# A change to a kernel

A Trainium2 kernel in raw Bass. Each change is traced through the code before it is run; then its result is given, and at the end why.

## The inputs

From the reference program:

~~~python
kernel_name = 'mk_macaron_d1_jaxref_r8_b293f8'
~~~

The reference program's inputs, by name, type and shape:

~~~text
L0_attn_x: float32 [2, 2048, 128]
L0_attn_rope_cos: float32 [508, 4]
L0_attn_rope_sin: float32 [508, 4]
L0_attn_wq: float32 [128, 128]
L0_attn_wk: float32 [128, 128]
L0_attn_wv: float32 [128, 128]
L0_attn_wo: float32 [128, 128]
L0_attn_q_norm_w: float32 [8]
L0_attn_k_norm_w: float32 [8]
L0_ffn_gate_w: float32 [8, 128]
L0_ffn_w_gate: float32 [8, 128, 176]
L0_ffn_w_up: float32 [8, 128, 176]
L0_ffn_w_down: float32 [8, 176, 128]
L0_ffn_sw_gate: float32 [128, 176]
L0_ffn_sw_up: float32 [128, 176]
L0_ffn_sw_down: float32 [176, 128]
L0_ffn_shared_gate_w: float32 [1, 128]
~~~

## The kernel

This version passes the check below. Parts that the changes do not touch are left out, as marked.

~~~python
from contextlib import ExitStack
# ... lines 2 to 7 stand in the diff
AX = mybir.AxisListType
P = 128
D = 128
BATCH, SEQ = 2, 2048
T = BATCH * SEQ
NT = T // P
BLK = 512
NB = T // BLK
# ... lines 16 to 21 stand in the diff
HEADS, HD = 16, 8
HD1 = HD + 1
BH = BATCH * HEADS
PATCH = 508
KT = SEQ // P
LN_EPS, RMS_EPS = 1e-5, 1e-6
BUFS = 3
PROBS = 4
PRIME = 1
PAIRS = [(0, 0), (0, 1), (0, 2), (1, 0), (1, 1), (2, 0)]
# ... lines 32 to 37 stand in the diff
def build(nc, x_in, rope_cos, rope_sin, wq, wk, wv, wo, q_norm_w, k_norm_w, gate_w, w_gate, w_up,
          w_down, sw_gate, sw_up, sw_down, shared_gate_w, c_ident, c_expert_rows, c_head_rows,
          c_dim_rows, c_pair_rows, c_head_mean, c_swap, c_rank, out):
    x_dram = x_in.rearrange("b (n p) d -> p (b n) d", p=P)
    out_dram = out.rearrange("b (n p) d -> p (b n) d", p=P)
    q_rows = nc.dram_tensor("q_rows", (BH, KR, SEQ), BF16).ap()
    k_rows = nc.dram_tensor("k_rows", (BH, KR, SEQ), BF16).ap()
    o_rows = nc.dram_tensor("o_rows", (BH, HD, SEQ), F32).ap()
    den_rows = nc.dram_tensor("den_rows", (BH, 1, SEQ), F32).ap()
    nc.disable_value_cache = True
    with ExitStack() as ctx:
        def sb(name, shape, dt=F32):
            return ctx.enter_context(nc.sbuf_tensor(name, shape, dt))
        def sem(name):
# ... lines 52 to 61 stand in the diff
        head_rows = sb("head_rows", [HEADS, P])
# ... lines 63 to 108 stand in the diff
        rows32 = tb("ld_rows32", [3 * (E + 1), CH * P])
        dim_rows = tb("ld_dim_rows", [HD, P])
        pair_rows = tb("ld_pair_rows", [HD // 2, 2, P])
        raw_nw = tb("ld_nw", [HD, 2])
        first_turned = P - (PATCH - (TPB - 1) * P)
        block = tmp.enter_context(nc.Block())
        @block.sync
        def _(sp):
            sp.dma_start(ident[:], g["c_ident"]).then_inc(consts, 16)
            for i, w in enumerate(("wq", "wk", "wv", "wo")):
# ... lines 119 to 126 left out
            sp.wait_ge(filled, 2)
            for i, t in enumerate(("rope_cos", "rope_sin")):
                head = P - first_turned
                sp.dma_start(raw_rope[first_turned:P, i, 0, :], g[t][0:head, :]).then_inc(consts, 16)
# ... lines 131 to 158 stand in the diff
            for i in range(4):
                pe.transpose(ps[:, i, 0:D], raw[:, i, :], ident[:]).then_inc(turned, 1)
            pe.transpose(ps[:, 4, 0:E + 1], raw_gate[:], ident[0:E + 1, 0:E + 1]).then_inc(turned, 1)
            pe.matmul(ps[:, 5, 0:2], dim_rows[:], raw_nw[:], start=True, stop=True).then_inc(turned, 1)
            for i in range(2):
# ... lines 164 to 277 stand in the diff
    exped = sem(tag + "_exped")
    split = sem(tag + "_split")
    turned = sem(tag + "_turned")
    kept = sem(tag + "_kept")
    NE = E + 1
    with ExitStack() as tmp:
        def tb(name, shape, dt=F32):
            return tmp.enter_context(nc.sbuf_tensor(f"{tag}_{name}", shape, dt))
        ex = tb("ex", [P, NT, E])
        ex9 = tb("ex9", [P, NT, 1])
        prob = tb("prob", [P, NT, E])
        key = tb("key", [P, NT, E])
        first = tb("first", [P, NT, E])
        both = tb("both", [P, NT, E])
        rest = tb("rest", [P, NT, E])
# ... lines 293 to 295 left out
        parts = tb("parts", [P, NT, 3, NE], BF16)
        block = tmp.enter_context(nc.Block())
# ... lines 298 to 336 left out
        def _(act):
            act.activation(ex9[:], logits[:, :, E:NE], ACT.Exp, scale=-1.0).then_inc(exped, 1)
            act.wait_ge(shifted, 1)
            act.activation(ex[:], ex[:], ACT.Exp).then_inc(exped, 1)
            for b in range(NB):
                act.wait_ge(turned, b + 1)
                act.activation(combT[:, b * BLK:(b + 1) * BLK],
                               ps[0:3 * NE, b % 2, :].bitcast(BF16)[:, 0:BLK], ACT.Copy).then_inc(kept, 1)
        @block.tensor
        def _(pe):
            pe.wait_ge(split, 1)
            for b in range(NB):
                if b >= 2:
                    pe.wait_ge(kept, b - 1)
                for j in range(TPB):
# ... lines 352 to 444 stand in the diff
                q_head, k_head, vals = head_buffers
                for i in range(BUFS):
                    pool.memset(q_head[i][:], 0.0)
                    pool.memset(k_head[i][:], 1.0)
                    pool.memset(vals[i][:, :, HD:32], 0.0).then_inc(zeroed, 1)
                pool.wait_ge(zeroed, BUFS)
                for i in range(BUFS):
                    pool.memset(vals[i][:, :, HD:HD1], 1.0)
        if out_dram is not None:
            @block.sync
            def _(sp):
                with sp.Fori(0, NB) as blk:
                    sp.wait_ge(added, blk + 1 + PRIME)
                    sp.dma_start(out_dram[:, bass.ds(blk * TPB, TPB), :],
                                 x[:, bass.ds(blk * TPB, TPB), :]).then_inc(stored, 16)
                sp.wait_ge(stored, 16 * NB)
def qkv_phase(nc, sem, ps, xnT, weights, norm_w, head_mean, swap, rope, ident, v, q_rows, k_rows):
    projected = sem("qk_projected")
# ... lines 463 to 465 left out
    rooted = sem("qk_rooted")
    raised = sem("qk_raised")
    normed = sem("qk_normed")
# ... lines 469 to 478 left out
    SLOTS = {j: [n for n, pair in enumerate(PAIRS) if pair[0] == j] for j in range(3)}
    KSLOTS = {j: [n for n, pair in enumerate(PAIRS) if pair[1] == j] for j in range(3)}
    with ExitStack() as tmp:
        def tb(name, shape, dt=F32):
            return tmp.enter_context(nc.sbuf_tensor("qk_" + name, shape, dt))
# ... lines 484 to 486 left out
        rstd = tb("rstd", [P, 2, BLK])
        qn = tb("qn", [P, 2, BLK])
        rot = tb("rot", [P, 2, BLK])
        r1 = tb("r1", [P, 2, BLK])
        parts = tb("parts", [P, 2, 3, BLK], BF16)
        vT = tb("vT", [P, BLK])
        block = tmp.enter_context(nc.Block())
        N_ROPE = 2 * 3
        @block.tensor
        def _(pe):
            prime(pe, meaned, v_turned)
            with pe.Fori(0, BATCH) as b:
                for n in range(BPS):
                    blk = b * BPS + n
# ... lines 501 to 508 stand in the diff
                    pe.wait_ge(v_kept, blk + 1 + PRIME)
                    pe.wait_ge(v_done, blk + PRIME)
                    for j in range(TPB):
                        last = pe.transpose(ps[:, 5, j * P:(j + 1) * P], vT[:, j * P:(j + 1) * P], ident[:])
                    last.then_inc(v_turned, 1)
                    if n == BPS - 1:
                        for i in range(2):
                            pe.wait_ge(normed, blk * 2 + i + 1)
                            pe.matmul(ps[:, 6 + i, :], swap[:], qn[:, i, :], start=True, stop=True).then_inc(swapped, 1)
        @block.scalar
        def _(act):
# ... lines 520 to 575 left out
        def _(sp):
            prime(sp, stored)
            with sp.Fori(0, BATCH) as b:
                for n in range(BPS):
                    blk = b * BPS + n
                    for i, (rows, slots) in enumerate(((q_rows, SLOTS), (k_rows, KSLOTS))):
                        heads = rows[bass.ds(b * HEADS, HEADS), :, n * BLK:(n + 1) * BLK]
                        for j in range(3):
                            if j < 2:
                                sp.wait_ge((part0, part1)[j], blk * 2 + i + 1 + (PRIME if j == 0 else 0))
                            else:
                                sp.wait_ge(split, blk * 4 + 2 * i + 2)
# ... lines 588 to 594 stand in the diff
    TURNS = BH - AHEAD
    assert TURNS % BUFS == 0 and STEPS % BUFS == 1
    qk_loaded = [sem(f"at_qk_loaded{i}") for i in range(BUFS)]
# ... lines 598 to 603 left out
    scored = sem("at_scored")
    exped = sem("at_exped")
    weighed = sem("at_weighed")
    values_placed = sem("at_values_placed")
    sums_kept = sem("at_sums_kept")
# ... lines 609 to 618 stand in the diff
        mparts = tb("mparts", [P, MR, KT], BF16)
        mrows = tb("mrows", [MR * KT, P], BF16)
        sums = tb("sums", [P, BLK])
        block = tmp.enter_context(nc.Block())
        S, M, O, X = 0, 3, 6, 7
        @block.gpsimd
        def _(pool):
            def place(h, i):
                head = v[:].rearrange("p b h t d -> p (b h) t d")[:, h, :, :]
                pool.tensor_copy(vals[i][:, :, 0:HD], head).then_inc(values_placed, 1)
# ... lines 629 to 652 left out
            def turn(h, i):
                place_maxima(h + 1, (i + 1) % BUFS)
                sp.wait_ge(weighed, (h + 1) * KT + PRIME)
                load(h + BUFS, i)
                store_sums(h)
# ... lines 658 to 689 left out
            def turn(h, i, last=False):
                for g in range(1, KT):
                    if not (isinstance(h, int) and h == 0 and g < PROBS):
                        act.wait_ge(weighed, h * KT + max(g - PROBS, -1) + 1 + PRIME)
                    exps(h, i, g)
                    if g == LAG + 2 and not last:
                        keep_maxima(h + 1)
                if not last:
                    act.wait_ge(weighed, (h + 1) * KT - PROBS + 1 + PRIME)
                    exps(h + 1, i + 1, 0)
                keep_sums(h)
# ... lines 701 to 726 left out
            def weigh(h, i, g):
                pe.wait_ge(exped, h * STEPS + (g + 1) * CHUNKS)
                if g == 0:
                    pe.wait_ge(values_placed, h + 1)
                    pe.wait_ge(sums_kept, h + PRIME)
                for c in range(CHUNKS):
                    last = pe.matmul(ps[32 * c:32 * c + 32, O, :], vals[i][:, g, :], prob[:, g % PROBS, c, :],
                                     start=(g == 0), stop=(g == KT - 1), skip_group_check=True)
                last.then_inc(weighed, 1)
# ... lines 736 to 770 left out
        def _(dve):
            def maxima(h, i):
# ... lines 773 to 779 left out
                dve.wait_ge(max_step, at + 1)
                dve.wait_ge(max_turned, h + PRIME)
                dve.tensor_copy(mparts[:, 0, :], neg[:]).then_inc(max_step, 1)
                dve.wait_ge(max_step, at + 2)
                dve.tensor_tensor(res[:], neg[:], mparts[:, 0, :], ALU.subtract).then_inc(max_step, 1)
                dve.wait_ge(max_step, at + 3)
                dve.tensor_copy(mparts[:, 1, :], res[:]).then_inc(max_step, 1)
                dve.wait_ge(max_step, at + 4)
                dve.tensor_tensor(mparts[:, 2, :], res[:], mparts[:, 1, :], ALU.subtract).then_inc(max_step, 1)
            with dve.Fori(0, TURNS // BUFS) as it:
                for i in range(BUFS):
# ... lines 791 to 797 stand in the diff
    divided = sem("op_divided")
    projected = sem("op_projected")
    added = sem("op_added")
    with ExitStack() as tmp:
        def tb(name, shape):
            return tmp.enter_context(nc.sbuf_tensor("op_" + name, shape, F32))
        o = tb("o", [P, 2, BLK])
        den = tb("den", [HEADS, 2, BLK])
        inv = tb("inv", [HEADS, 2, BLK])
        oT = tb("oT", [P, 2, BLK])
        block = tmp.enter_context(nc.Block())
        @block.sync
        def _(sp):
            with sp.Fori(0, BATCH) as b:
                for n in range(BPS):
                    blk, i = b * BPS + n, n % 2
                    if n >= 2:
                        sp.wait_ge(divided, blk - 1 + PRIME)
                    else:
                        sp.wait_ge(divided, b * BPS + PRIME)
                    cols = slice(n * BLK, (n + 1) * BLK)
                    heads = bass.ds(b * HEADS, HEADS)
                    sp.dma_start(o[:, i, :], o_rows[heads, :, cols]).then_inc(loaded[i], 16)
                    sp.dma_start(den[:, i, :], den_rows[heads, :, cols]).then_inc(loaded[i], 16)
        @block.vector
        def _(dve):
            prime(dve, divided)
            with dve.Fori(0, BATCH) as b:
                for n in range(BPS):
                    blk, i = b * BPS + n, n % 2
                    dve.wait_ge(loaded[i], (b * (BPS // 2) + n // 2 + 1) * 32)
                    dve.reciprocal(inv[:, i, :], den[:, i, :]).then_inc(inverted, 1)
                    dve.wait_ge(spread, blk + 1)
                    dve.tensor_tensor(oT[:, i, :], o[:, i, :], ps[:, i, :], ALU.mult).then_inc(divided, 1)
# ... lines 832 to 837 stand in the diff
                for n in range(BPS):
                    blk, i = b * BPS + n, n % 2
                    pe.wait_ge(inverted, blk + 1)
                    pe.matmul(ps[:, i, :], head_rows[:], inv[:, i, :], start=True, stop=True).then_inc(spread, 1)
                    pe.wait_ge(divided, blk + 1 + PRIME)
                    for j in range(TPB):
                        last = pe.matmul(ps[:, 2 + i, j * D:(j + 1) * D], oT[:, i, j * P:(j + 1) * P], woT[:],
                                         start=True, stop=True)
                    last.then_inc(projected, 1)
# ... lines 847 to 868 left out
def kernel(**inputs):
# ... lines 870 to 875 left out
    for name in _INS:
        a = _np.ascontiguousarray(inputs[name])
        arrays[f"in_{name}_dram"] = a
        args.append(nc.dram_tensor(f"in_{name}_dram", a.shape, _mybir.dt.from_np(a.dtype), kind="ExternalInput").ap())
    for name, a in _constants().items():
        arrays[f"const_{name}_dram"] = a
        args.append(nc.dram_tensor(f"const_{name}_dram", a.shape, _mybir.dt.from_np(a.dtype), kind="ExternalInput").ap())
    args.append(nc.dram_tensor("out_0_dram", (BATCH, SEQ, D), F32, kind="ExternalOutput").ap())
# ... lines 884 to 886 left out
~~~

## The check

Each version is built for the chip and then run in the instruction-level simulator with its race detector on. The run must end, and the outputs must be finite and agree with the reference within bounds. A version can fail by a data race, a semaphore race, a deadlock, NaN or inf, wrong values, a read of memory that it has not written, or a refusal by the build. The simulator fills memory that was never written with NaN and refuses most reads of bytes that still belong to an earlier tile.

## Change 1, to the kernel above

~~~diff
--- before.py
+++ after.py
@@ -2,6 +2,7 @@
 import concourse.bass as bass
 from concourse import mybir
 F32 = mybir.dt.float32
+F32R = mybir.dt.float32r
 BF16 = mybir.dt.bfloat16
 ALU = mybir.AluOpType
 ACT = mybir.ActivationFunctionType
@@ -16,6 +17,7 @@
 TPB = BLK // P
 BPS = SEQ // BLK
 E = 8
+NE2 = -(-(E + 1) // 2) * 2
 I = 176
 R = (E + 1) * I
 CH = -(-R // P)
@@ -32,6 +34,8 @@
 KR = len(PAIRS) * HD
 MR = 3
 MROW = 96
+HI, LO = 0, 1
+PASSES = [(HI, HI), (HI, LO), (LO, HI)]
 def prime(eng, *sems):
     for s in sems:
         eng.sem_inc(s, PRIME)
@@ -52,10 +56,11 @@
             return ctx.enter_context(nc.semaphore(name))
         ps = ctx.enter_context(nc.psum_tensor("ps", [P, 8, BLK], F32))
         x = sb("x", [P, NT, D])
-        xnT = sb("xnT", [P, T])
-        wgate = sb("wgate", [P, CH * P])
-        wup = sb("wup", [P, CH * P])
-        wdown = sb("wdown", [P, CH, D])
+        stats = sb("stats", [P, NT, 6])
+        xnT = [sb("xnT" + part, [P, T], F32R) for part in ("_hi", "_lo")]
+        wgate = [sb("wgate" + part, [P, CH * P], F32R) for part in ("_hi", "_lo")]
+        wup = [sb("wup" + part, [P, CH * P], F32R) for part in ("_hi", "_lo")]
+        wdown = [sb("wdown" + part, [P, CH, D], F32R) for part in ("_hi", "_lo")]
         ident = sb("ident", [P, P])
         identb = sb("identb", [P, P], BF16)
         expert_rows = sb("expert_rows", [3 * (E + 1), CH * P], BF16)
@@ -63,46 +68,50 @@
         head_mean = sb("head_mean", [P, P])
         swap = sb("swap", [P, P])
         rank = sb("rank", [P, E])
-        gateT = sb("gateT", [P, E + 1])
-        wqT = sb("wqT", [P, D])
-        wkT = sb("wkT", [P, D])
-        wvT = sb("wvT", [P, D])
+        gateT = [sb("gateT" + part, [P, NE2], F32R) for part in ("_hi", "_lo")]
+        wqT = [sb("wqT" + part, [P, D], F32R) for part in ("_hi", "_lo")]
+        wkT = [sb("wkT" + part, [P, D], F32R) for part in ("_hi", "_lo")]
+        wvT = [sb("wvT" + part, [P, D], F32R) for part in ("_hi", "_lo")]
         woT = sb("woT", [P, D])
         norm_w = sb("norm_w", [P, 2])
         rope = sb("rope", [P, 2, BLK])
         logits = sb("logits", [P, NT, E + 1])
         combT = sb("combT", [3 * (E + 1), T], BF16)
         v = sb("v", [P, BATCH, HEADS, KT, HD])
-        work = sb("work", [P, max(CH, PROBS * BPS) * BLK])
         q_head = [sb(f"q_head{i}", [P, SEQ], BF16) for i in range(BUFS)]
         k_head = [sb(f"k_head{i}", [P, SEQ], BF16) for i in range(BUFS)]
         vals = [sb(f"vals{i}", [P, KT, 32]) for i in range(BUFS)]
         load_phase(nc, sem, sb, locals())
-        norm_phase(nc, sem, "n1", ps, x, xnT, ident, gateT, logits)
+        norm_phase(nc, sem, "n1", ps, x, stats, xnT, ident, gateT, logits)
         routing_phase(nc, sem, "r1", ps, logits, rank, identb, combT)
-        expert_phase(nc, sem, "e1", ps, x, xnT, wgate, wup, wdown, expert_rows, combT, ident, work,
-                     None, (q_head, k_head, vals))
-        norm_phase(nc, sem, "n2", ps, x, xnT, ident, None, None)
+        expert_phase(nc, sem, "e1", ps, x, xnT, wgate, wup, wdown, expert_rows, combT, ident,
+                     stats=stats, head_buffers=(q_head, k_head, vals))
+        norm_phase(nc, sem, "n2", ps, x, stats, xnT, ident)
         qkv_phase(nc, sem, ps, xnT, (wqT, wkT, wvT), norm_w, head_mean, swap, rope, ident, v,
                   q_rows, k_rows)
-        attention_phase(nc, sem, ps, v, identb, work, q_head, k_head, vals, q_rows, k_rows, o_rows,
+        attention_phase(nc, sem, ps, v, identb, q_head, k_head, vals, q_rows, k_rows, o_rows,
                         den_rows)
-        output_phase(nc, sem, ps, x, woT, head_rows, o_rows, den_rows)
-        norm_phase(nc, sem, "n3", ps, x, xnT, ident, gateT, logits)
+        output_phase(nc, sem, ps, x, stats, woT, head_rows, o_rows, den_rows)
+        norm_phase(nc, sem, "n3", ps, x, stats, xnT, ident, gateT, logits)
         routing_phase(nc, sem, "r3", ps, logits, rank, identb, combT)
-        expert_phase(nc, sem, "e3", ps, x, xnT, wgate, wup, wdown, expert_rows, combT, ident, work,
-                     out_dram)
+        expert_phase(nc, sem, "e3", ps, x, xnT, wgate, wup, wdown, expert_rows, combT, ident,
+                     out_dram=out_dram)
 def load_phase(nc, sem, sb, g):
     ps, ident = g["ps"], g["ident"]
     loaded = sem("ld_loaded")
+    x_loaded = [sem(f"ld_x_loaded{i}") for i in range(4)]
+    w_loaded = [sem("ld_" + w) for w in ("wgate", "wup", "wdown")]
+    rounded = sem("ld_rounded")
     consts = sem("ld_consts")
     filled = sem("ld_filled")
     turned = sem("ld_turned")
     copied = sem("ld_copied")
+    lows = sem("ld_lows")
     with ExitStack() as tmp:
         def tb(name, shape, dt=F32):
             return tmp.enter_context(nc.sbuf_tensor(name, shape, dt))
         raw = tb("ld_raw", [P, 4, D])
+        raw_w = [tb("ld_raw_" + w, [P, CH * P]) for w in ("wgate", "wup", "wdown")]
         raw_gate = tb("ld_gate", [E + 1, D])
         raw_rope = tb("ld_rope", [P, 2, TPB, HD // 2])
         ropeT = tb("ld_ropeT", [HD // 2, 2, BLK])
@@ -131,28 +140,36 @@
                 sp.dma_start(raw_rope[:, i, 1:TPB, :],
                              g[t][head:PATCH, :].rearrange("(n p) d -> p n d", p=P)).then_inc(consts, 16)
             sp.wait_ge(consts, 16 * 16)
-            sp.wait_ge(loaded, 16 * 15)
+            sp.wait_ge(loaded, 16 * 4)
         @block.gpsimd
         def _(pool):
             n = NT // 4
             for i in range(4):
-                pool.dma_start(g["x"][:, i * n:(i + 1) * n, :], g["x_dram"][:, i * n:(i + 1) * n, :]).then_inc(loaded, 16)
-            pool.dma_start(g["wgate"][:, 0:E * I].rearrange("h (e i) -> h e i", e=E),
-                           g["w_gate"].rearrange("e h i -> h e i")).then_inc(loaded, 16)
-            pool.dma_start(g["wgate"][:, E * I:R], g["sw_gate"]).then_inc(loaded, 16)
-            pool.dma_start(g["wup"][:, 0:E * I].rearrange("h (e i) -> h e i", e=E),
-                           g["w_up"].rearrange("e h i -> h e i")).then_inc(loaded, 16)
-            pool.dma_start(g["wup"][:, E * I:R], g["sw_up"]).then_inc(loaded, 16)
+                pool.dma_start(g["x"][:, i * n:(i + 1) * n, :],
+                               g["x_dram"][:, i * n:(i + 1) * n, :]).then_inc(x_loaded[i], 16)
+            for i, (routed, shared) in enumerate((("w_gate", "sw_gate"), ("w_up", "sw_up"))):
+                pool.dma_start(raw_w[i][:, 0:E * I].rearrange("h (e i) -> h e i", e=E),
+                               g[routed].rearrange("e h i -> h e i")).then_inc(w_loaded[i], 16)
+                pool.dma_start(raw_w[i][:, E * I:R], g[shared]).then_inc(w_loaded[i], 16)
             full = E * I // P
             assert full * P == E * I and (CH - full - 1) * P < I <= (CH - full) * P
-            pool.dma_start(g["wdown"][:, 0:full, :],
-                           g["w_down"].rearrange("e i h -> (e i) h").rearrange("(c p) h -> p c h", p=P)).then_inc(loaded, 16)
-            pool.dma_start(g["wdown"][:, full, :], g["sw_down"][0:P, :]).then_inc(loaded, 16)
-            pool.dma_start(g["wdown"][0:I - P, full + 1, :], g["sw_down"][P:I, :]).then_inc(loaded, 16)
+            down = raw_w[2][:].rearrange("p (c d) -> p c d", c=CH)
+            pool.dma_start(down[:, 0:full, :],
+                           g["w_down"].rearrange("e i h -> (e i) h").rearrange("(c p) h -> p c h", p=P)).then_inc(w_loaded[2], 16)
+            pool.dma_start(down[:, full, :], g["sw_down"][0:P, :]).then_inc(w_loaded[2], 16)
+            pool.wait_ge(filled, 2)
+            pool.dma_start(down[0:I - P, full + 1, :], g["sw_down"][P:I, :]).then_inc(w_loaded[2], 16)
             pool.dma_start(g["head_rows"][:], g["c_head_rows"]).then_inc(loaded, 16)
             pool.dma_start(g["head_mean"][:], g["c_head_mean"]).then_inc(loaded, 16)
             pool.dma_start(g["swap"][:], g["c_swap"]).then_inc(loaded, 16)
             pool.dma_start(g["rank"][:], g["c_rank"]).then_inc(loaded, 16)
+        @block.scalar
+        def _(act):
+            act.wait_ge(filled, 2)
+            for i, w in enumerate(("wgate", "wup", "wdown")):
+                act.wait_ge(w_loaded[i], 16 * (2 if i < 2 else 3))
+                hi = g[w][HI][:] if i < 2 else g[w][HI][:].rearrange("p c d -> p (c d)")
+                act.activation(hi, raw_w[i][:], ACT.Copy).then_inc(rounded, 1)
         @block.tensor
         def _(pe):
             pe.wait_ge(consts, 16 * 16)
@@ -164,114 +181,144 @@
                 for n in range(TPB):
                     last = pe.transpose(ps[0:HD // 2, 6 + i, n * P:(n + 1) * P], raw_rope[:, i, n, :], ident[:])
                 last.then_inc(turned, 1)
+            pe.wait_ge(lows, 4)
             for i in range(2):
                 pe.wait_ge(copied, 7 + i)
                 pe.matmul(ps[:, i, :], pair_rows[:, i, :], ropeT[:, i, :], start=True, stop=True).then_inc(turned, 1)
         @block.vector
         def _(dve):
-            dve.memset(g["wgate"][:, R:], 0.0)
-            dve.memset(g["wup"][:, R:], 0.0)
+            dve.memset(raw_w[0][:, R:], 0.0)
+            dve.memset(raw_w[1][:, R:], 0.0)
+            dve.memset(raw_w[2][32:64, (CH - 1) * P:], 0.0)
+            dve.memset(raw_w[2][64:P, (CH - 1) * P:], 0.0)
+            for part in g["gateT"]:
+                dve.memset(part[:].bitcast(F32), 0.0)
             dve.memset(raw_rope[:, 0, :, :], 1.0).then_inc(filled, 1)
             dve.memset(raw_rope[:, 1, :, :], 0.0).then_inc(filled, 1)
             dve.wait_ge(turned, 6)
-            for i, w in enumerate(("wqT", "wkT", "wvT", "woT")):
-                dve.tensor_copy(g[w][:], ps[:, i, 0:D]).then_inc(copied, 1)
-            dve.tensor_copy(g["gateT"][:], ps[:, 4, 0:E + 1]).then_inc(copied, 1)
+            small = [(g[w], ps[:, i, 0:D]) for i, w in enumerate(("wqT", "wkT", "wvT"))]
+            small.append((g["gateT"], ps[:, 4, 0:E + 1]))
+            for parts, made in small:
+                dve.tensor_copy(parts[HI][:, 0:made.shape[-1]], made).then_inc(copied, 1)
+            dve.tensor_copy(g["woT"][:], ps[:, 3, 0:D]).then_inc(copied, 1)
             dve.tensor_scalar(g["norm_w"][:, 0:1], ps[:, 5, 0:1], float(HD) ** -0.5, None, ALU.mult).then_inc(copied, 1)
             for i in range(2):
                 dve.wait_ge(turned, 7 + i)
                 dve.tensor_copy(ropeT[:, i, :], ps[0:HD // 2, 6 + i, :]).then_inc(copied, 1)
+            dve.wait_ge(copied, 4)
+            for parts, made in small:
+                n = made.shape[-1]
+                dve.tensor_tensor(parts[LO][:, 0:n], made, parts[HI][:, 0:n].bitcast(F32), ALU.subtract).then_inc(lows, 1)
             dve.tensor_copy(g["norm_w"][:, 1:2], ps[:, 5, 1:2])
             dve.tensor_copy(g["identb"][:], ident[:])
             dve.tensor_copy(g["expert_rows"][:], rows32[:])
             for i in range(2):
                 dve.wait_ge(turned, 9 + i)
                 dve.tensor_copy(g["rope"][:, i, :], ps[:, i, :])
-def norm_phase(nc, sem, tag, ps, x, xnT, ident, gateT, logits):
-    made = sem(tag + "_made")
-    turned = [sem(f"{tag}_turned{i}") for i in range(2)]
-    kept = [sem(f"{tag}_kept{i}") for i in range(2)]
+            for n in range(NT):
+                if n % (NT // 4) == 0:
+                    dve.wait_ge(x_loaded[n // (NT // 4)], 16)
+                dve.bn_stats(g["stats"][:, n, :], g["x"][:, n, :])
+            for i, w in enumerate(("wgate", "wup", "wdown")):
+                dve.wait_ge(rounded, i + 1)
+                hi, lo = (a[:] if i < 2 else a[:].rearrange("p c d -> p (c d)") for a in g[w])
+                dve.tensor_tensor(lo, raw_w[i][:], hi.bitcast(F32), ALU.subtract)
+def norm_phase(nc, sem, tag, ps, x, stats, xnT, ident, gateT=None, logits=None):
+    step = sem(tag + "_step")
+    rooted = sem(tag + "_rooted")
+    normed = sem(tag + "_normed")
+    turned = sem(tag + "_turned")
+    rounded = sem(tag + "_rounded")
+    rest = sem(tag + "_rest")
     scored = sem(tag + "_scored")
-    scored_kept = sem(tag + "_scored_kept")
-    back = sem(tag + "_back")
-    back_kept = sem(tag + "_back_kept")
-    rooted = sem(tag + "_rooted")
-    STEPS = 2 * TPB + 8
+    kept = sem(tag + "_kept")
+    TURNED, SCORED, BANKS = 0, 4, 3
     with ExitStack() as tmp:
-        stats = tmp.enter_context(nc.sbuf_tensor(tag + "_stats", [P, 2, TPB, 6], F32))
-        tmp3 = tmp.enter_context(nc.sbuf_tensor(tag + "_tmp3", [P, 2, 3, TPB], F32))
-        mean = tmp.enter_context(nc.sbuf_tensor(tag + "_mean", [P, 2, TPB], F32))
-        std = tmp.enter_context(nc.sbuf_tensor(tag + "_std", [P, 2, TPB], F32))
-        rstd = tmp.enter_context(nc.sbuf_tensor(tag + "_rstd", [P, 2, TPB], F32))
-        xn = tmp.enter_context(nc.sbuf_tensor(tag + "_xn", [P, 2, TPB, D], F32))
-        lgT = tmp.enter_context(nc.sbuf_tensor(tag + "_lgT", [E + 1, BLK], F32))
+        def tb(name, shape):
+            return tmp.enter_context(nc.sbuf_tensor(f"{tag}_{name}", shape, F32))
+        total = tb("total", [P, NT])
+        diff = tb("diff", [P, NT])
+        within = tb("within", [P, NT])
+        mean = tb("mean", [P, NT])
+        between = tb("between", [P, NT])
+        spread = tb("spread", [P, NT])
+        var = tb("var", [P, NT])
+        std = tb("std", [P, NT])
+        rstd = tb("rstd", [P, NT])
+        xn = tb("xn", [P, 2, TPB, D])
         block = tmp.enter_context(nc.Block())
         @block.vector
         def _(dve):
-            with dve.Fori(0, NB // 2) as it:
-                for par in range(2):
-                    blk = it * 2 + par
-                    for j in range(TPB):
-                        dve.bn_stats(stats[:, par, j, :], x[:, blk * TPB + j, :]).then_inc(made, 1)
-                    even, odd = stats[:, par, :, 0:3], stats[:, par, :, 3:6]
-                    dve.wait_ge(made, blk * STEPS + TPB)
-                    dve.tensor_tensor(tmp3[:, par, 0, :], even[:, :, 1], odd[:, :, 1], ALU.add).then_inc(made, 1)
-                    dve.tensor_tensor(tmp3[:, par, 1, :], even[:, :, 1], odd[:, :, 1], ALU.subtract).then_inc(made, 1)
-                    dve.tensor_tensor(tmp3[:, par, 2, :], even[:, :, 2], odd[:, :, 2], ALU.add).then_inc(made, 1)
-                    dve.wait_ge(made, blk * STEPS + TPB + 3)
-                    dve.tensor_scalar(mean[:, par, :], tmp3[:, par, 0, :], 0.5, None, ALU.mult).then_inc(made, 1)
-                    dve.scalar_tensor_tensor(tmp3[:, par, 1, :], tmp3[:, par, 1, :], 0.25, tmp3[:, par, 1, :],
-                                             ALU.mult, ALU.mult).then_inc(made, 1)
-                    dve.tensor_scalar(tmp3[:, par, 2, :], tmp3[:, par, 2, :], 1.0 / D, LN_EPS, ALU.mult,
-                                      ALU.add).then_inc(made, 1)
-                    dve.wait_ge(made, blk * STEPS + TPB + 6)
-                    dve.tensor_tensor(std[:, par, :], tmp3[:, par, 1, :], tmp3[:, par, 2, :], ALU.add).then_inc(made, 1)
-                    dve.wait_ge(rooted, blk + 1)
-                    dve.reciprocal(rstd[:, par, :], std[:, par, :]).then_inc(made, 1)
-                    dve.wait_ge(made, blk * STEPS + TPB + 8)
-                    dve.wait_ge(turned[par], it + PRIME)
-                    for j in range(TPB):
-                        dve.tensor_scalar(xn[:, par, j, :], x[:, blk * TPB + j, :], mean[:, par, j:j + 1],
-                                          rstd[:, par, j:j + 1], ALU.subtract, ALU.mult).then_inc(made, 1)
+            even, odd = stats[:, :, 0:3], stats[:, :, 3:6]
+            dve.tensor_tensor(total[:], even[:, :, 1], odd[:, :, 1], ALU.add).then_inc(step, 1)
+            dve.tensor_tensor(diff[:], even[:, :, 1], odd[:, :, 1], ALU.subtract).then_inc(step, 1)
+            dve.tensor_tensor(within[:], even[:, :, 2], odd[:, :, 2], ALU.add).then_inc(step, 1)
+            dve.wait_ge(step, 3)
+            dve.scalar_tensor_tensor(between[:], diff[:], 0.25, diff[:], ALU.mult, ALU.mult).then_inc(step, 1)
+            dve.tensor_scalar(spread[:], within[:], 1.0 / D, LN_EPS, ALU.mult, ALU.add).then_inc(step, 1)
+            dve.tensor_scalar(mean[:], total[:], 0.5, None, ALU.mult).then_inc(step, 1)
+            dve.wait_ge(step, 6)
+            dve.tensor_tensor(var[:], between[:], spread[:], ALU.add).then_inc(step, 1)
+            dve.wait_ge(rooted, 1)
+            dve.reciprocal(rstd[:], std[:]).then_inc(step, 1)
+            dve.wait_ge(step, 8)
+            def low(b):
+                dve.wait_ge(rounded, b + 1)
+                cols = slice(b * BLK, (b + 1) * BLK)
+                dve.tensor_tensor(xnT[LO][:, cols], ps[:, TURNED + b % BANKS, :], xnT[HI][:, cols].bitcast(F32),
+                                  ALU.subtract).then_inc(rest, 1)
+            for b in range(NB):
+                if b >= 2:
+                    dve.wait_ge(turned, b - 1)
+                for j in range(TPB):
+                    n = b * TPB + j
+                    last = dve.tensor_scalar(xn[:, b % 2, j, :], x[:, n, :], mean[:, n:n + 1], rstd[:, n:n + 1],
+                                             ALU.subtract, ALU.mult)
+                last.then_inc(normed, 1)
+                if b >= 1:
+                    low(b - 1)
+            low(NB - 1)
         @block.tensor
         def _(pe):
-            prime(pe, *turned)
-            with pe.Fori(0, NB // 2) as it:
-                for par in range(2):
-                    blk = it * 2 + par
-                    pe.wait_ge(made, blk * STEPS + STEPS)
-                    pe.wait_ge(kept[par], it + PRIME)
-                    for j in range(TPB):
-                        last = pe.transpose(ps[:, par, j * P:(j + 1) * P], xn[:, par, j, :], ident[:])
-                    last.then_inc(turned[par], 1)
-                    if gateT is None:
-                        continue
-                    pe.wait_ge(kept[par], it + 1 + PRIME)
-                    pe.matmul(ps[0:E + 1, 2, :], gateT[:], xnT[:, bass.ds(blk * BLK, BLK)],
-                              start=True, stop=True).then_inc(scored, 1)
-                    pe.wait_ge(scored_kept, blk + 1)
-                    for j in range(TPB):
-                        last = pe.matmul(ps[:, 3, j * (E + 1):(j + 1) * (E + 1)], lgT[:, j * P:(j + 1) * P],
-                                         ident[0:E + 1, 0:E + 1], start=True, stop=True)
-                    last.then_inc(back, 1)
+            def route(b):
+                pe.wait_ge(rest, b + 1)
+                if b >= 2:
+                    pe.wait_ge(kept, b - 1)
+                for j in range(TPB):
+                    tokens = slice((b * TPB + j) * P, (b * TPB + j + 1) * P)
+                    for n, (xp, wp) in enumerate(PASSES):
+                        last = pe.matmul(ps[:, SCORED + b % 2, j * NE2:(j + 1) * NE2], xnT[xp][:, tokens], gateT[wp][:],
+                                         start=(n == 0), stop=(n == len(PASSES) - 1))
+                last.then_inc(scored, 1)
+            for b in range(NB):
+                pe.wait_ge(normed, b + 1)
+                if b >= BANKS:
+                    pe.wait_ge(rest, b - BANKS + 1)
+                for j in range(TPB):
+                    last = pe.transpose(ps[:, TURNED + b % BANKS, j * P:(j + 1) * P], xn[:, b % 2, j, :], ident[:])
+                last.then_inc(turned, 1)
+                if gateT is not None and b >= 2:
+                    route(b - 2)
+            if gateT is not None:
+                route(NB - 2)
+                route(NB - 1)
         @block.scalar
         def _(act):
-            prime(act, *kept)
-            with act.Fori(0, NB // 2) as it:
-                for par in range(2):
-                    blk = it * 2 + par
-                    act.wait_ge(made, blk * STEPS + TPB + 7)
-                    act.activation(std[:, par, :], std[:, par, :], ACT.Sqrt).then_inc(rooted, 1)
-                    act.wait_ge(turned[par], it + 1 + PRIME)
-                    act.activation(xnT[:, bass.ds(blk * BLK, BLK)], ps[:, par, :], ACT.Copy).then_inc(kept[par], 1)
-                    if gateT is None:
-                        continue
-                    act.wait_ge(scored, blk + 1)
-                    act.activation(lgT[:], ps[0:E + 1, 2, :], ACT.Copy).then_inc(scored_kept, 1)
-                    act.wait_ge(back, blk + 1)
-                    act.activation(logits[:, bass.ds(blk * TPB, TPB), :],
-                                   ps[:, 3, 0:TPB * (E + 1)].rearrange("p (n e) -> p n e", e=E + 1),
-                                   ACT.Copy).then_inc(back_kept, 1)
+            def keep(b):
+                act.wait_ge(scored, b + 1)
+                act.activation(logits[:, b * TPB:(b + 1) * TPB, :],
+                               ps[:, SCORED + b % 2, 0:TPB * NE2].rearrange("p (n e) -> p n e", e=NE2)[:, :, 0:E + 1],
+                               ACT.Copy).then_inc(kept, 1)
+            act.wait_ge(step, 7)
+            act.activation(std[:], var[:], ACT.Sqrt).then_inc(rooted, 1)
+            for b in range(NB):
+                act.wait_ge(turned, b + 1)
+                act.activation(xnT[HI][:, b * BLK:(b + 1) * BLK], ps[:, TURNED + b % BANKS, :], ACT.Copy).then_inc(rounded, 1)
+                if gateT is not None and b >= 3:
+                    keep(b - 3)
+            if gateT is not None:
+                for b in range(NB - 3, NB):
+                    keep(b)
 def routing_phase(nc, sem, tag, ps, logits, rank, identb, combT):
     step = sem(tag + "_step")
     shifted = sem(tag + "_shifted")
@@ -352,93 +399,155 @@
                     last = pe.transpose(ps[0:3 * NE, b % 2, :].bitcast(BF16)[:, j * P:(j + 1) * P],
                                         parts[:, b * TPB + j, :, :].rearrange("p a e -> p (a e)"), identb[:])
                 last.then_inc(turned, 1)
-def expert_phase(nc, sem, tag, ps, x, xnT, wgate, wup, wdown, expert_rows, combT, ident, work, out_dram,
-                 head_buffers=None):
+def expert_phase(nc, sem, tag, ps, x, xnT, wgate, wup, wdown, expert_rows, combT, ident, stats=None,
+                 head_buffers=None, out_dram=None):
     gated = sem(tag + "_gated")
     upped = sem(tag + "_upped")
     spread = sem(tag + "_spread")
     silued = sem(tag + "_silued")
     product = sem(tag + "_product")
-    hidden_ready = sem(tag + "_hidden")
+    weighted = sem(tag + "_weighted")
+    rounded = sem(tag + "_rounded")
+    hidden_ready = sem(tag + "_hidden_ready")
     summed = sem(tag + "_summed")
     summed_kept = sem(tag + "_summed_kept")
     turned = sem(tag + "_turned")
     added = sem(tag + "_added")
     stored = sem(tag + "_stored")
     zeroed = sem(tag + "_zeroed")
-    hidden = work[:, 0:CH * BLK].rearrange("p (c t) -> p c t", c=CH)
     rows = [min(P, R - c * P) for c in range(CH)]
+    SLOTS = 4
+    fours = 2 * CH - 3 * (-2 * CH % SLOTS)
+    slot = [n % SLOTS if n < fours else (n - fours) % 3 for n in range(2 * CH)]
+    assert fours >= 0 and fours % SLOTS == 0
     with ExitStack() as tmp:
-        silu = tmp.enter_context(nc.sbuf_tensor(tag + "_silu", [P, 2, BLK], F32))
-        prod = tmp.enter_context(nc.sbuf_tensor(tag + "_prod", [P, 2, BLK], F32))
-        yT = tmp.enter_context(nc.sbuf_tensor(tag + "_yT", [P, BLK], F32))
+        def tb(name, shape, dt=F32):
+            return tmp.enter_context(nc.sbuf_tensor(f"{tag}_{name}", shape, dt))
+        silu = tb("silu", [P, 2, BLK])
+        prod = tb("prod", [P, 2, BLK])
+        full = tb("full", [P, 2, BLK])
+        hidden = [tb("hidden" + part, [P, SLOTS, BLK], F32R) for part in ("_hi", "_lo")]
+        yT = tb("yT", [P, BLK])
         block = tmp.enter_context(nc.Block())
         GATE, UP, SPREAD, Y, YT = 0, 2, 4, 6, 7
+        def over_blocks(eng, first, turn):
+            first()
+            with eng.Fori(0, NB // 2 - 1) as it:
+                for par in range(2):
+                    turn(it * 2 + par, par, False)
+            turn(NB - 2, 0, False)
+            turn(NB - 1, 1, True)
         @block.tensor
         def _(pe):
-            with pe.Fori(0, NB // 2) as it:
-                for par in range(2):
-                    blk = it * 2 + par
-                    tokens = bass.ds(blk * BLK, BLK)
-                    def up(c):
-                        i, cols = (par + c) % 2, slice(c * P, (c + 1) * P)
-                        pe.matmul(ps[:, GATE + i, :], wgate[:, cols], xnT[:, tokens],
-                                  start=True, stop=True).then_inc(gated, 1)
-                        pe.matmul(ps[:, UP + i, :], wup[:, cols], xnT[:, tokens],
-                                  start=True, stop=True).then_inc(upped, 1)
-                        pe.matmul(ps[:, SPREAD + i, :], expert_rows[:, cols], combT[:, tokens],
-                                  start=True, stop=True).then_inc(spread, 1)
-                    def down(c):
-                        return pe.matmul(ps[:, Y, :], wdown[0:rows[c], c, :], hidden[0:rows[c], c, :],
-                                         start=(c == 0), stop=(c == CH - 1))
-                    up(0)
-                    up(1)
-                    for c in range(2, CH):
-                        pe.wait_ge(hidden_ready, blk * CH + c - 1)
-                        up(c)
-                        if c == 2:
-                            pe.wait_ge(summed_kept, blk + PRIME)
-                        down(c - 2)
-                    pe.wait_ge(hidden_ready, blk * CH + CH - 1)
-                    down(CH - 2)
-                    pe.wait_ge(hidden_ready, blk * CH + CH)
-                    down(CH - 1).then_inc(summed, 1)
-                    pe.wait_ge(summed_kept, blk + 1 + PRIME)
-                    pe.wait_ge(added, blk + PRIME)
-                    for j in range(TPB):
-                        last = pe.transpose(ps[:, YT, j * P:(j + 1) * P], yT[:, j * P:(j + 1) * P], ident[:])
-                    last.then_inc(turned, 1)
+            def up(blk, par, c):
+                n, i, cols = blk * CH + c, (par + c) % 2, slice(c * P, (c + 1) * P)
+                tokens = bass.ds(blk * BLK, BLK)
+                if not (isinstance(n, int) and n < 2):
+                    pe.wait_ge(weighted, n - 1)
+                for bank, w, done in ((GATE, wgate, gated), (UP, wup, upped)):
+                    for m, (wp, xp) in enumerate(PASSES):
+                        last = pe.matmul(ps[:, bank + i, :], w[wp][:, cols], xnT[xp][:, tokens],
+                                         start=(m == 0), stop=(m == len(PASSES) - 1))
+                    last.then_inc(done, 1)
+                pe.matmul(ps[:, SPREAD + i, :], expert_rows[:, cols], combT[:, tokens],
+                          start=True, stop=True).then_inc(spread, 1)
+            def down(blk, par, c):
+                pe.wait_ge(hidden_ready, blk * CH + c + 1)
+                if c == 0:
+                    pe.wait_ge(summed_kept, blk + PRIME)
+                at = slot[par * CH + c]
+                for m, (wp, hp) in enumerate(PASSES):
+                    last = pe.matmul(ps[:, Y, :], wdown[wp][0:rows[c], c, :], hidden[hp][0:rows[c], at, :],
+                                     start=(c == 0 and m == 0), stop=(c == CH - 1 and m == len(PASSES) - 1))
+                if c == CH - 1:
+                    last.then_inc(summed, 1)
+            def first():
+                for c in range(3):
+                    up(0, 0, c)
+                down(0, 0, 0)
+            def turn(blk, par, last):
+                for c in range(3, CH + 3):
+                    if c < CH:
+                        up(blk, par, c)
+                    elif not last:
+                        up(blk + 1, 1 - par, c - CH)
+                    if c - 2 < CH:
+                        down(blk, par, c - 2)
+                    elif not last:
+                        down(blk + 1, 1 - par, c - 2 - CH)
+                pe.wait_ge(summed_kept, blk + 1 + PRIME)
+                pe.wait_ge(added, blk + PRIME)
+                for j in range(TPB):
+                    tr = pe.transpose(ps[:, YT, j * P:(j + 1) * P], yT[:, j * P:(j + 1) * P], ident[:])
+                tr.then_inc(turned, 1)
+            over_blocks(pe, first, turn)
         @block.scalar
         def _(act):
+            def gate(blk, par, c):
+                i = (par + c) % 2
+                act.wait_ge(gated, blk * CH + c + 1)
+                act.activation(silu[:, i, :], ps[:, GATE + i, :], ACT.Silu).then_inc(silued, 1)
+            def round_hidden(blk, par, c):
+                act.wait_ge(weighted, blk * CH + c + 1)
+                act.activation(hidden[HI][:, slot[par * CH + c], :], full[:, (par + c) % 2, :], ACT.Copy).then_inc(rounded, 1)
+            def first():
+                gate(0, 0, 0)
+                gate(0, 0, 1)
+                round_hidden(0, 0, 0)
+            def turn(blk, par, last):
+                for c in range(1, CH + 1):
+                    if c + 1 < CH:
+                        gate(blk, par, c + 1)
+                    elif not last:
+                        gate(blk + 1, 1 - par, c + 1 - CH)
+                    if c < CH:
+                        round_hidden(blk, par, c)
+                    elif not last:
+                        round_hidden(blk + 1, 1 - par, 0)
+                act.wait_ge(summed, blk + 1)
+                act.activation(yT[:], ps[:, Y, :], ACT.Copy).then_inc(summed_kept, 1)
             prime(act, summed_kept)
-            with act.Fori(0, NB // 2) as it:
-                for par in range(2):
-                    blk = it * 2 + par
-                    for c in range(CH):
-                        i = (par + c) % 2
-                        act.wait_ge(gated, blk * CH + c + 1)
-                        act.activation(silu[:, i, :], ps[:, GATE + i, :], ACT.Silu).then_inc(silued, 1)
-                    act.wait_ge(summed, blk + 1)
-                    act.activation(yT[:], ps[:, Y, :], ACT.Copy).then_inc(summed_kept, 1)
+            over_blocks(act, first, turn)
         @block.vector
         def _(dve):
+            def weigh(blk, par, c):
+                n, i = blk * CH + c, (par + c) % 2
+                dve.wait_ge(silued, n + 1)
+                dve.wait_ge(upped, n + 1)
+                dve.tensor_tensor(prod[:, i, :], silu[:, i, :], ps[:, UP + i, :], ALU.mult).then_inc(product, 1)
+                dve.wait_ge(product, n + 1)
+                dve.wait_ge(spread, n + 1)
+                dve.tensor_tensor(full[:, i, :], prod[:, i, :], ps[:, SPREAD + i, :], ALU.mult).then_inc(weighted, 1)
+            def low(blk, par, c):
+                n, i, at = blk * CH + c, (par + c) % 2, slot[par * CH + c]
+                dve.wait_ge(rounded, n + 1)
+                dve.tensor_tensor(hidden[LO][:, at, :], full[:, i, :], hidden[HI][:, at, :].bitcast(F32),
+                                  ALU.subtract).then_inc(hidden_ready, 1)
+            def first():
+                weigh(0, 0, 0)
+                for c in range(2):
+                    weigh(0, 0, c + 1)
+                    low(0, 0, c)
+            def turn(blk, par, last):
+                for c in range(2, CH + 2):
+                    if c + 1 < CH:
+                        weigh(blk, par, c + 1)
+                    elif not last:
+                        weigh(blk + 1, 1 - par, c + 1 - CH)
+                    if c < CH:
+                        low(blk, par, c)
+                    elif not last:
+                        low(blk + 1, 1 - par, c - CH)
+                dve.wait_ge(turned, blk + 1)
+                tiles = x[:, bass.ds(blk * TPB, TPB), :].rearrange("p n d -> p (n d)")
+                dve.scalar_tensor_tensor(tiles, ps[:, YT, :], 0.5, tiles, ALU.mult, ALU.add).then_inc(added, 1)
+                if stats is not None:
+                    dve.wait_ge(added, blk + 1 + PRIME)
+                    for j in range(TPB):
+                        dve.bn_stats(stats[:, bass.ds(blk * TPB + j, 1), :].rearrange("p n s -> p (n s)"),
+                                     x[:, bass.ds(blk * TPB + j, 1), :].rearrange("p n d -> p (n d)"))
             prime(dve, added)
-            with dve.Fori(0, NB // 2) as it:
-                for par in range(2):
-                    blk = it * 2 + par
-                    for c in range(CH):
-                        i = (par + c) % 2
-                        dve.wait_ge(silued, blk * CH + c + 1)
-                        dve.wait_ge(upped, blk * CH + c + 1)
-                        dve.tensor_tensor(prod[:, i, :], silu[:, i, :], ps[:, UP + i, :],
-                                          ALU.mult).then_inc(product, 1)
-                        dve.wait_ge(product, blk * CH + c + 1)
-                        dve.wait_ge(spread, blk * CH + c + 1)
-                        dve.tensor_tensor(hidden[:, c, :], prod[:, i, :], ps[:, SPREAD + i, :],
-                                          ALU.mult).then_inc(hidden_ready, 1)
-                    dve.wait_ge(turned, blk + 1)
-                    tiles = x[:, bass.ds(blk * TPB, TPB), :].rearrange("p n d -> p (n d)")
-                    dve.scalar_tensor_tensor(tiles, ps[:, YT, :], 0.5, tiles, ALU.mult, ALU.add).then_inc(added, 1)
+            over_blocks(dve, first, turn)
         if head_buffers is not None:
             @block.gpsimd
             def _(pool):
@@ -501,8 +610,10 @@
                     pe.wait_ge(part0, blk * 2 + PRIME)
                     pe.wait_ge(v_kept, blk + PRIME)
                     for i in range(3):
-                        pe.matmul(ps[:, i, :], weights[i][:], xnT[:, bass.ds(blk * BLK, BLK)],
-                                  start=True, stop=True).then_inc(projected, 1)
+                        for m, (wp, xp) in enumerate(PASSES):
+                            last = pe.matmul(ps[:, i, :], weights[i][wp][:], xnT[xp][:, bass.ds(blk * BLK, BLK)],
+                                             start=(m == 0), stop=(m == len(PASSES) - 1))
+                        last.then_inc(projected, 1)
                     for i in range(2):
                         pe.wait_ge(squared, blk * 2 + i + 1)
                         pe.matmul(ps[:, 3 + i, :], head_mean[:], sq[:, i, :], start=True, stop=True).then_inc(meaned, 1)
@@ -588,7 +699,7 @@
                             for slot in slots[j]:
                                 sp.dma_start(heads[:, slot * HD:(slot + 1) * HD, :], parts[:, i, j, :]).then_inc(stored, 16)
             sp.wait_ge(stored, 16 * 2 * len(PAIRS) * NB + PRIME)
-def attention_phase(nc, sem, ps, v, identb, work, q, k, vals, q_rows, k_rows, o_rows, den_rows):
+def attention_phase(nc, sem, ps, v, identb, q, k, vals, q_rows, k_rows, o_rows, den_rows):
     CHUNKS = SEQ // BLK
     STEPS = KT * CHUNKS
     AHEAD, LAG = 2, 11
@@ -609,10 +720,10 @@
     sums_stored = sem("at_sums_stored")
     SUM_DMAS = 2 * CHUNKS
     VSTEPS = 5
-    prob = work[:, 0:PROBS * CHUNKS * BLK].rearrange("p (g c t) -> p g c t", g=PROBS, c=CHUNKS)
     with ExitStack() as tmp:
         def tb(name, shape, dt=F32):
             return tmp.enter_context(nc.sbuf_tensor("at_" + name, shape, dt))
+        prob = tb("prob", [P, PROBS, CHUNKS, BLK])
         mx = tb("mx", [P, KT, CHUNKS])
         neg = tb("neg", [P, KT])
         res = tb("res", [P, KT])
@@ -791,7 +902,7 @@
                     maxima(it * BUFS + i, i)
             for h in range(TURNS, BH):
                 maxima(h, h % BUFS)
-def output_phase(nc, sem, ps, x, woT, head_rows, o_rows, den_rows):
+def output_phase(nc, sem, ps, x, stats, woT, head_rows, o_rows, den_rows):
     loaded = [sem(f"op_loaded{i}") for i in range(2)]
     inverted = sem("op_inverted")
     spread = sem("op_spread")
@@ -832,6 +943,10 @@
                     dve.wait_ge(projected, blk + 1)
                     tiles = x[:, bass.ds(blk * TPB, TPB), :].rearrange("p n d -> p (n d)")
                     dve.tensor_tensor(tiles, ps[:, 2 + i, :], tiles, ALU.add).then_inc(added, 1)
+                    dve.wait_ge(added, blk + 1)
+                    for j in range(TPB):
+                        dve.bn_stats(stats[:, bass.ds(blk * TPB + j, 1), :].rearrange("p n s -> p (n s)"),
+                                     x[:, bass.ds(blk * TPB + j, 1), :].rearrange("p n d -> p (n d)"))
         @block.tensor
         def _(pe):
             with pe.Fori(0, BATCH) as b:
~~~

### Trace

1. The diff, in order.
- `F32R`, `NE2 = 10`, `PASSES`: constants.
- `build`: `stats` moves out of the norm phase. `xnT`, `wgate`, `wup`, `wdown`, `gateT` and `wqT`/`wkT`/`wvT` become hi/lo pairs in F32R; `work` goes.
- `load_phase`: new `x_loaded`, `w_loaded`, `rounded`, `lows`; raw weights staged, rounded by ScalarE, remainders by VectorE.
- `norm_phase`: rewritten and unrolled, banks 0-2 for transposes, 4-5 for scores.
- `expert_phase`: software pipeline, four hidden slots, three passes per product, stats appended.
- `qkv_phase`: three passes. `attention_phase`: own `prob`. `output_phase`: `bn_stats` after each add.

2. Space. `R = 1584`, `CH = 13`. Persistent bytes per partition: x 16384, stats 768, xnT 32768, three weights 39936, v 16384, head buffers 30720, combT 8192, rope 4096, expert_rows 3328, the rest about 7160: 159736. The load phase adds 34952, giving 194688. Expert adds 30720. Attention adds 32768 for `prob` plus small printed tiles. The Trainium skill's SBUF page gives about 208 KiB usable, 212992 bytes. The printed sums are well below it; the qkv phase has a few left-out declarations.

3. Load padding. Is every raw byte written before `act.activation(hi, raw_w[i][:], ...)`? Gate and up: 0:1408, 1408:1584 by DMA, 1584:1664 by memset. Down: `full = 11`, chunk 11 from `sw_down[0:128]`, chunk 12 partitions 0:48 by DMA, 32:64 and 64:128 by memset. The overlap 32:48 is ordered: Pool executes `wait_ge(filled, 2)` before that DMA, and both `filled` memsets follow on VectorE's FIFO. ScalarE waits `filled` 2 and 32, 32 or 48 on `w_loaded[i]`, the full totals of 2, 2 and 3 DMAs. All bytes have a writer.

4. Load counts. `copied`: four hi copies, woT 5, norm_w 6, ropeT 7 and 8; PE still waits `7 + i`. Low parts wait `copied` 4. They read banks 0, 1, 2 and 4, while PE next writes banks 0 and 1. `pe.wait_ge(lows, 4)` stands ahead of that, and the lows need only `turned` 8, which PE gave before. No cycle. `loaded` has four constant DMAs, wait 64. `dve.wait_ge(rounded, i + 1)` covers the staged weights transitively.

5. `gateT` has 10 columns and the copies fill 9. Column 9 of both parts comes from `dve.memset(part[:].bitcast(F32), 0.0)`, so no unwritten read. The memset and copy order is fixed through `filled`, the rope DMAs, `consts` and `turned`. Could the build object to an F32 producer of an F32R operand? The Trainium skill does not say; this stays a small residual risk.

6. Norm statistics. `step` is 3 after total, diff and within; 6 after between, spread and mean; 7 after var. ScalarE waits 7, writes `std`, VectorE waits `rooted` 1, reciprocal gives 8, wait 8. Algebra: (diff/2)² + within/128 + eps, as before. First-time stats come from `bn_stats` behind `x_loaded`, n2 from e1, n3 from the output phase.

7. Norm pipeline. b=0: xn slot 0, bank 0. b=3: VectorE waits `turned` 2 so slot 1 is free; PE waits `rest` 1, meaning low(0) has read bank 0, and low(0) itself waited `rounded` 1. b=7: bank 1 waits `rest` 5, low(4). Can ScalarE and VectorE meet in one bank? low(b) waits `rounded` b+1, after the copy of that bank. PE at b+1 and b+2 uses the other two banks. They stay apart.

8. Scores. route(6) waits `kept` 5, keep(4), which ScalarE performs at b=7 after `turned` 8, already given. route(7) waits 6, keep(5), which needs `scored` 6, given by route(5) at b=7. No deadlock. Four column groups in one bank each begin with start, but they finish one after another, so clearing the bits loses no open sum. The operand `xnT[xp][:, tokens]` as lhsT gives tokens by experts directly, and `[:, :, 0:E + 1]` drops the extra column.

9. Expert slots. `fours = 26 - 6 = 20`; n=20..25 take 0,1,2,0,1,2, then n=0 takes 0. Smallest reuse distance is 3. Does round_hidden(n) overwrite a slot still read by down(n-3)? PE order is up(n), down(n-2), so down(n-3) precedes up(n). `weighted` n+1 needs `spread` n+1, the last matmul of up(n); the skill's TensorE page states that matmuls complete in program order. At n=23 slot 0 was down(20), done. At the wrap, n=26 reuses 23, also done. The distance is exactly sufficient.

10. Other expert buffers. up(n) waits `weighted` n-1, so weigh(n-2) has read GATE's silu, UP and SPREAD. gate(n) follows `gated` n+1, so silu is free. weigh(n) overwrites full[n%2] after low(n-2), which waited `rounded` n-1. In `first`: weigh 0,1, low 0, weigh 2, low 1; turn starts weigh 3, low 2. Each holds. Parity of 13·blk+c equals par+c.

11. Turn boundary, possible cycle? PE at c=15: up(next,2) needs weigh(next,0), which needs gate(next,0), issued by ScalarE at c=12. down(next,0) needs low(next,0), whose round is ScalarE's c=13, before its `summed` wait. `summed` comes from down(12) at PE c=14. VectorE's weigh(next,2) needs gate(next,2), in ScalarE's next turn, after a `summed` already reached. low(next,1) likewise. PE then transposes, giving `turned`. Last turn: PE ends with down(12), ScalarE rounds 12, VectorE lows 12; no dangling next block. The loop covers 0..5, explicit turns 6 and 7.

12. Stats after updates. Expert: `added` is primed and the wait is blk+1+PRIME, the exact new add. Output: `added` is not primed in the vector body and the wait is blk+1. Both close the same-engine read after write. Output bank 2+i reuse stays behind `divided`, issued after the add two blocks earlier.

13. Qkv: each group of three passes ends with start/stop in its own bank and one `projected` increment, so the count is unchanged. All F32R matmuls have both operands F32R; VectorE remainders read hi as F32 and have at most one PSUM input. `prob` is written by exps as before, no longer sharing with hidden. Three passes omit only lo·lo, a small term.

14. Nothing found fails. The riskiest new access is the hidden slot reused at distance 3; `weighted` n+1 through `spread`, behind down(n-3) on PE, closes it. The residual doubt is a builder rule on the F32 memset of `gateT`. A pass is expected.

Verdict before the run: it passes the check (chance of passing: 84 in 100).

### Result

The version passed the check.

## Why change 1 passed

A near version failed with a data race:

~~~text
RaceCondition: Single-core race (core 0)
WRITE(ld_raw_wdown) without proper synchronization with prior op WRITE(ld_raw_wdown) which is DVE instruction #3, but this WRITE is only synchronized with DVE instructions through #0. The current op is SDMA packets on SWDGE queue 0 (qPoolDynamic) engines 0,1,2,3,4,5,6,7,8,9,10,11,12,13,14,15 (#10 on engine 0).
Prior Instruction I-123 : DVE Memset out=[dt.float32@ld_raw_wdown_set+54784:[[1664, 32], [1, 128]]] mode=Const constant=0 
[cut]
~~~

From that version to this one:

~~~diff
--- before.py
+++ after.py
@@ -158,4 +158,5 @@
                            g["w_down"].rearrange("e i h -> (e i) h").rearrange("(c p) h -> p c h", p=P)).then_inc(w_loaded[2], 16)
             pool.dma_start(down[:, full, :], g["sw_down"][0:P, :]).then_inc(w_loaded[2], 16)
+            pool.wait_ge(filled, 2)
             pool.dma_start(down[0:I - P, full + 1, :], g["sw_down"][P:I, :]).then_inc(w_loaded[2], 16)
             pool.dma_start(g["head_rows"][:], g["c_head_rows"]).then_inc(loaded, 16)
~~~

The easiest place to break was the last chunk of the staged down weights. `dve.memset(raw_w[2][32:64, (CH - 1) * P:], 0.0)` writes partitions 32 to 63. `pool.dma_start(down[0:I - P, full + 1, :], ...)` writes partitions 0 to 47 of the same 128 columns, since `I - P` is 48 and `full + 1` is 12. Partitions 32 to 47 therefore have two writers on different queues, and the DMA must land last.

`pool.wait_ge(filled, 2)` secures that. Both `filled` increments sit on memsets issued after the `raw_w[2]` memsets. The Trainium skill's PSUM page calls the VectorE queue strict FIFO, and the checker accepted the order.

The near version lacks only that wait. Its message names a DMA on `qPoolDynamic` writing `ld_raw_wdown` against DVE instruction #3, `[[1664, 32], [1, 128]]` at +54784. That offset is 32 × 1664 + 1536, exactly the 32:64 memset. The DMA was synchronized only through DVE #0. The deciding rule, stated by the message, is that two writes to the same bytes need an ordering.

ScalarE's own `act.wait_ge(filled, 2)` orders its reads after the memsets, but cannot order the DMA against them. On a chip, a late memset could zero loaded weight rows; this was not run.

The trace in hindsight. The forecast was right. Step 3 decided it: it found the overlap 32:48 and closed it with `wait_ge(filled, 2)`, the very line the near version lacks. Step 14 ranked hidden-slot reuse at distance 3 as the riskiest access; that reuse does hold, while the near run shows the staging overlap fails without its wait. The pass settles step 5's doubt for this build: the F32 `bitcast` memset of `gateT` was accepted. Step 2 rested partly on left-out declarations for the qkv phase, and step 13's "`prob` is written by exps as before" rested on left-out lines.

To carry over. When a change stages a buffer with zero fills on VectorE and loads on a DMA queue, compute the partition and column range of each writer; where both overlap, look for a wait on the issuing queue before that DMA, because a reader's own wait does not order the two writes.
